# A change to a kernel

A Trainium2 kernel in Tile. Each change is traced through the code before it is run; then its result is given, and at the end why.

## The inputs

From the reference program:

~~~python
kernel_name = 'mk_recurrent_d1_jaxref_r8_7a787b'
_drawn_inputs = setup_inputs
def setup_inputs(seed: int=0):
    np.random.seed(seed)
    _w = jnp.asarray
    def _L0_attn_setup():
        import jax, jax.numpy as jnp
        import numpy as np
        NUM_HEADS = 1
        LN_EPS = 1e-05
        key = jax.random.key(seed)
        ks = jax.random.split(key, 4)
        B, L, D = (8, 512, 128)
        x = jax.random.normal(ks[0], (B, L, D), dtype=jnp.float32)
        qkv_w = jax.random.normal(ks[1], (3 * D, D), dtype=jnp.float32) * np.float32(np.sqrt(1.0 / D))
        qkv_b = jnp.zeros((3 * D,), dtype=jnp.float32)
        proj_w = jax.random.normal(ks[2], (D, D), dtype=jnp.float32) * np.float32(np.sqrt(1.0 / D))
        proj_b = jnp.zeros((D,), dtype=jnp.float32)
        return {'x': x, 'norm_w': jnp.ones((D,), dtype=jnp.float32), 'norm_b': jnp.zeros((D,), dtype=jnp.float32), 'qkv_w': qkv_w, 'qkv_b': qkv_b, 'proj_w': proj_w, 'proj_b': proj_b}
    _L0_attn_in = _L0_attn_setup()
    def _L0_ffn_setup():
        import jax, jax.numpy as jnp
        import numpy as np
        TOP_K = 8
        key = jax.random.key(seed)
        ks = jax.random.split(key, 5)
        B, S, H = (2, 256, 128)
        E, F = (16, 352)
        return {'hidden_states': jax.random.normal(ks[0], (B, S, H), dtype=jnp.float32), 'router_w': jax.random.normal(ks[1], (E, H), dtype=jnp.float32) * (1.0 / np.sqrt(H)), 'gate_w': jax.random.normal(ks[2], (E, F, H), dtype=jnp.float32) * (1.0 / np.sqrt(H)), 'up_w': jax.random.normal(ks[3], (E, F, H), dtype=jnp.float32) * (1.0 / np.sqrt(H)), 'down_w': jax.random.normal(ks[4], (E, H, F), dtype=jnp.float32) * (1.0 / np.sqrt(F))}
    _L0_ffn_in = _L0_ffn_setup()
    _d = {'L0_attn_x': _L0_attn_in['x'], 'L0_attn_norm_w': _L0_attn_in['norm_w'], 'L0_attn_norm_b': _L0_attn_in['norm_b'], 'L0_attn_qkv_w': _L0_attn_in['qkv_w'], 'L0_attn_qkv_b': _L0_attn_in['qkv_b'], 'L0_attn_proj_w': _L0_attn_in['proj_w'], 'L0_attn_proj_b': _L0_attn_in['proj_b'], 'L0_ffn_router_w': _L0_ffn_in['router_w'], 'L0_ffn_gate_w': _L0_ffn_in['gate_w'], 'L0_ffn_up_w': _L0_ffn_in['up_w'], 'L0_ffn_down_w': _L0_ffn_in['down_w']}
    _x0 = _d['L0_attn_x']
    _d['L0_attn_x'] = jax.random.normal(jax.random.fold_in(jax.random.key(seed), 1), (4, 512, 128), dtype=_x0.dtype)
    del _x0
    return _d
def setup_inputs(seed=0):
    import zlib
    import numpy as np
    out = dict(_drawn_inputs(seed))
    spreads = {'L0_attn_norm_w': (1.0, 0.2),
     'L0_attn_norm_b': (0.0, 0.393),
     'L0_attn_qkv_b': (0.0, 0.351),
     'L0_attn_proj_b': (0.0, 0.561)}
    factors = {}
    for name, (base, spread) in spreads.items():
        noise = np.random.default_rng([zlib.crc32(name.encode()), seed]).standard_normal(out[name].shape)
        drawn = base * np.exp(spread * noise) if base else spread * noise
        out[name] = jnp.asarray(drawn.astype(out[name].dtype))
    for name, factor in factors.items():
        out[name] = (out[name] * factor).astype(out[name].dtype)
    return out
~~~

## The kernel

This version passes the check below.

~~~python
from contextlib import ExitStack
import concourse.bass as bass
import concourse.tile as tile
from concourse import mybir
from concourse.bass import ds, ts
from concourse.masks import make_identity
from concourse._compat import with_exitstack
F32 = mybir.dt.float32
F32R = mybir.dt.float32r
I32 = mybir.dt.int32
AF = mybir.ActivationFunctionType
ALU = mybir.AluOpType
AX = mybir.AxisListType
ET = mybir.EngineType
P = 128
TOP_K = 8
EPS = 1e-5
LOWEST = -3.0e38
CAP = 1120
WIN = 96
@with_exitstack
def kernel_body(
    ctx: ExitStack,
    tc: tile.TileContext,
    x: bass.AP,
    w_small: bass.AP,
    cols: bass.AP,
    rows: bass.AP,
    w_exp: bass.AP,
    out: bass.AP,
):
    nc = tc.nc
    B, L, D = x.shape
    E = w_exp.shape[0]
    F = (w_exp.shape[2] - 3 * D) // 2
    NJ = L // P
    NT = B * NJ
    assert D == P and L == 512 and 2 * P < F <= 3 * P and E == 16
    CH = [(c * P, min(P, F - c * P)) for c in range(3)]
    NBS = [(n, min(384, CAP - n)) for n in range(0, CAP, 384)]
    S = list(range(1, E - 1))
    NS = len(S)
    att_scale = 1.0 / float(L) ** 0.5
    const = ctx.enter_context(tc.tile_pool(name="const", bufs=1))
    weights = ctx.enter_context(tc.tile_pool(name="weights", bufs=2))
    tok = ctx.enter_context(tc.tile_pool(name="tok", bufs=1))
    small = ctx.enter_context(tc.tile_pool(name="small", bufs=4))
    work = ctx.enter_context(tc.tile_pool(name="work", bufs=1))
    ffn = ctx.enter_context(tc.tile_pool(name="ffn", bufs=2))
    dram = ctx.enter_context(tc.tile_pool(name="dram", bufs=1, space=bass.MemoryType.DRAM))
    PSUM = bass.MemoryType.PSUM
    ps_t = ctx.enter_context(tc.tile_pool(name="ps_t", bufs=2, space=PSUM))
    ps_g = ctx.enter_context(tc.tile_pool(name="ps_g", bufs=2, space=PSUM))
    ps_u = ctx.enter_context(tc.tile_pool(name="ps_u", bufs=3, space=PSUM))
    ps_y = ctx.enter_context(tc.tile_pool(name="ps_y", bufs=1, space=PSUM))
    raws = {}
    def load_raw(e):
        raws[e] = weights.tile([P, 2 * F + 3 * D], F32, tag="raw", name=f"raw{e}")
        nc.sync.dma_start(raws[e], w_exp[e])
    def load_x(t, b):
        nc.sync.dma_start(t, x[b].rearrange("(j p) d -> p j d", p=P))
        return t
    acc = tok.tile([P, NT, D], F32, tag="acc", name="acc")
    xt = {}
    for b in range(B):
        xt[b] = load_x(acc[:, b * NJ : (b + 1) * NJ, :], b)
        if b == 0:
            load_raw(0)
    ws = const.tile([P, w_small.shape[1]], F32, tag="ws", name="ws")
    nc.scalar.dma_start(ws, w_small)
    cs = const.tile([P, 3], F32, tag="cs", name="cs")
    nc.scalar.dma_start(cs, cols)
    rb = const.tile([P, 5 * D], F32, tag="rb", name="rb")
    nc.scalar.dma_start(rb, rows.to_broadcast([P, 5 * D]))
    w_qk, w_proj, w_v = ws[:, 0 : 2 * D], ws[:, 2 * D : 3 * D], ws[:, 3 * D : 4 * D]
    w_router = ws[:, 4 * D : 4 * D + E]
    norm_w, norm_b, v_b = (cs[:, i : i + 1] for i in range(3))
    proj_bb, norm_wb, norm_bb = (rb[:, ts(i, D)] for i in range(2, 5))
    ident = const.tile([P, P], F32, tag="ident", name="ident")
    make_identity(nc, ident)
    half = const.tile([P, NJ], F32, tag="half", name="half")
    nc.vector.memset(half, -0.5)
    ones = const.tile([P, P], F32, tag="ones", name="ones")
    nc.vector.memset(ones, 1.0)
    ones_r = const.tile([P, P], F32R, tag="ones_r", name="ones_r")
    nc.vector.tensor_copy(ones_r, ones)
    before = const.tile([P, P], F32R, tag="before", name="before")
    nc.gpsimd.affine_select(before, ones, [[1, P]], ALU.is_gt, 0.0, base=0, channel_multiplier=-1)
    place = const.tile([P, WIN], F32, tag="place", name="place")
    nc.gpsimd.iota(place, [[1, WIN]], base=1, channel_multiplier=0, allow_small_or_imprecise_dtypes=True)
    first_row = const.tile([P, E], F32, tag="first_row", name="first_row")
    nc.gpsimd.iota(first_row, [[CAP, E]], base=-CAP, channel_multiplier=0, allow_small_or_imprecise_dtypes=True)
    xn = tok.tile([P, NT, D], F32, tag="xn", name="xn")
    xn_hi = tok.tile([P, NT, D], F32R, tag="xn_hi", name="xn_hi")
    xn_lo = tok.tile([P, NT, D], F32R, tag="xn_lo", name="xn_lo")
    xT_hi = tok.tile([P, NT * P], F32R, tag="xT_hi", name="xT_hi")
    xT_lo = tok.tile([P, NT * P], F32R, tag="xT_lo", name="xT_lo")
    lg = tok.tile([P, NT, E], F32, tag="lg", name="lg")
    mx = tok.tile([P, NT, TOP_K], F32, tag="mx", name="mx")
    sel = tok.tile([P, NT, E], F32R, tag="sel", name="sel")
    dw = tok.tile([P, NT, E], F32, tag="dw", name="dw")
    turn = tok.tile([P, NT, E], F32, tag="turn", name="turn")
    r2 = tok.tile([P, NT], F32, tag="r2", name="r2")
    base_i = tok.tile([1, NT, E], I32, tag="base_i", name="base_i")
    row_i = tok.tile([P, NT, TOP_K], I32, tag="row_i", name="row_i")
    dwk = tok.tile([P, NT, TOP_K], F32, tag="dwk", name="dwk")
    flag_i = tok.tile([1, 1], I32, tag="flag_i", name="flag_i")
    yd = dram.tile([NS * CAP, D], F32, tag="yd", name="yd")
    xg_all = []
    for i in range(4):
        t = tok.tile([P, 2, CAP + WIN], F32R, tag=f"xg{i}", name=f"xg{i}")
        nc.gpsimd.memset(t.bitcast(F32), 0.0)
        xg_all.append(t)
    w_hi, w_lo = {}, {}
    PARTS = [(0, F), (F, F), (2 * F, 3 * D)]
    def split_weights(e, eng):
        w_hi[e] = weights.tile([P, 2 * F + 3 * D], F32R, tag="whi", name=f"whi{e}")
        w_lo[e] = weights.tile([P, 2 * F + 3 * D], F32R, tag="wlo", name=f"wlo{e}")
        for o, n in PARTS:
            nc.scalar.copy(w_hi[e][:, o : o + n], raws[e][:, o : o + n])
            eng.tensor_tensor(w_lo[e][:, o : o + n], raws[e][:, o : o + n], w_hi[e][:, o : o + n], ALU.subtract)
            yield
    wr_hi = const.tile([P, E], F32R, tag="wr_hi", name="wr_hi")
    wr_lo = const.tile([P, E], F32R, tag="wr_lo", name="wr_lo")
    def stats(src, name):
        mv = small.tile([P, NJ, 2], F32, tag="mv", name=f"mv_{name}")
        for j in range(NJ):
            st = small.tile([P, 6], F32, tag="st", name=f"st_{name}_{j}")
            nc.vector.bn_stats(st, src[:, j, :])
            nc.vector.bn_aggr(mv[:, j, :], st)
        return mv
    def rstd_of(dst, mv, name):
        std = small.tile([P, NJ], F32, tag="std", name=f"std_{name}")
        nc.vector.tensor_scalar(std, mv[:, :, 1], EPS, None, ALU.add)
        nc.gpsimd.tensor_tensor(dst, std, half, ALU.pow)
    def prepare(b):
        j0 = b * NJ
        mv = stats(xt[b], f"a{b}")
        rstd = small.tile([P, NJ], F32, tag="rstd", name=f"rstd{b}")
        rstd_of(rstd, mv, f"a{b}")
        for j in range(NJ):
            nc.vector.tensor_scalar(
                xn[:, j0 + j, :], xt[b][:, j, :], mv[:, j, 0:1], rstd[:, j : j + 1], ALU.subtract, ALU.mult
            )
        yield
        ps = ps_t.tile([P, L], F32, tag="t", name=f"ps_x{b}")
        for j in range(NJ):
            nc.tensor.transpose(ps[:, ts(j, P)], xn[:, j0 + j, :], ident)
        hi, lo = xT_hi[:, ts(b, L)], xT_lo[:, ts(b, L)]
        nc.scalar.copy(hi, ps)
        nc.vector.tensor_tensor(lo, ps, hi, ALU.subtract)
        yield
        pl = ps_t.tile([P, NJ, E], F32, tag="t", name=f"ps_l{b}")
        for j in range(NJ):
            jj = ts(j0 + j, P)
            nc.tensor.matmul(pl[:, j, :], xT_hi[:, jj], wr_hi, start=True, stop=False)
            nc.tensor.matmul(pl[:, j, :], xT_hi[:, jj], wr_lo, start=False, stop=False)
            nc.tensor.matmul(pl[:, j, :], xT_lo[:, jj], wr_hi, start=False, stop=True)
        nc.vector.tensor_copy(lg[:, j0 : j0 + NJ, :], pl)
        tok_hi, tok_lo = xn_hi[:, j0 : j0 + NJ, :], xn_lo[:, j0 : j0 + NJ, :]
        nc.scalar.copy(tok_hi, xn[:, j0 : j0 + NJ, :])
        nc.gpsimd.tensor_tensor(tok_lo, xn[:, j0 : j0 + NJ, :], tok_hi, ALU.subtract)
        yield
        rest = work.tile([P, NJ, E], F32, tag="rest", bufs=2, name=f"rest{b}")
        for j in range(NJ):
            nc.vector.max(mx[:, j0 + j, :], lg[:, j0 + j, :])
            nc.vector.match_replace(rest[:, j, :], mx[:, j0 + j, :], lg[:, j0 + j, :], LOWEST)
        nc.vector.tensor_tensor(sel[:, j0 : j0 + NJ, :], rest, lg[:, j0 : j0 + NJ, :], ALU.not_equal)
        yield
    bases = tok.tile([P, NT + 1, E], F32, tag="bases", name="bases")
    def places():
        pt = ps_t.tile([P, NT, E], F32, tag="t", name="ps_turn")
        nc.tensor.matmul(pt, before, sel, start=True, stop=True)
        pb = ps_t.tile([P, NT + 1, E], F32, tag="t", name="ps_base")
        for j in range(NT):
            n = NT - j
            nc.tensor.matmul(
                pb[:, j + 1 :, :],
                ones_r,
                sel[:, j : j + 1, :].to_broadcast([P, n, E]),
                start=(j == 0),
                stop=(j == NT - 1),
            )
        nc.vector.scalar_tensor_tensor(turn, pt, 1.0, sel, ALU.add, ALU.mult)
        nc.vector.memset(bases[:, 0, :], 0.0)
        nc.vector.tensor_copy(bases[:, 1:, :], pb[:, 1:, :])
        nc.vector.tensor_scalar(base_i, bases[0:1, 0:NT, :], float(CAP), None, ALU.min)
        yield
    def routes():
        key = work.tile([P, NT, E], F32, tag="key", name="key")
        nc.vector.tensor_tensor(key, bases[:, 0:NT, :], turn, ALU.add)
        nc.vector.scalar_tensor_tensor(
            key, key, float(CAP), first_row[:, None, :].to_broadcast([P, NT, E]), ALU.min, ALU.add
        )
        nc.vector.tensor_tensor(key, key, sel, ALU.mult)
        yield
        last = work.tile([P, NT, TOP_K], F32, tag="last", name="last")
        for j in range(NT):
            nc.vector.max(last[:, j, :], key[:, j, S[0] : S[-1] + 1])
            if j % 4 == 3:
                yield
        nc.vector.tensor_scalar(row_i, last, -1.0, 0.0, ALU.add, ALU.max)
        yield
        nc.vector.tensor_tensor(dw, lg, mx[:, :, 0:1].to_broadcast([P, NT, E]), ALU.subtract)
        nc.scalar.activation(dw, dw, AF.Exp)
        nc.vector.tensor_tensor(dw, dw, sel, ALU.mult)
        yield
        sm = small.tile([P, NT], F32, tag="sm", name="sm")
        nc.vector.tensor_reduce(sm, dw, AX.X, ALU.add)
        rs = small.tile([P, NT, 1], F32, tag="rs", name="rs")
        nc.vector.reciprocal(rs[:, :, 0], sm)
        nc.vector.tensor_tensor(dw, dw, rs.to_broadcast([P, NT, E]), ALU.mult)
        yield
        for b in range(B):
            j0 = b * NJ
            nc.gpsimd.tensor_tensor(
                acc[:, j0 : j0 + NJ, :],
                acc[:, j0 : j0 + NJ, :],
                dw[:, j0 : j0 + NJ, 0:1].to_broadcast([P, NJ, D]),
                ALU.mult,
            )
        ks, kd = key[:, :, S[0] : S[-1] + 1], dw[:, :, S[0] : S[-1] + 1]
        for r in range(TOP_K):
            eq = work.tile([P, NT, NS], F32, tag="eq", bufs=2, name=f"eq{r}")
            nc.vector.tensor_tensor(eq, ks, last[:, :, r : r + 1].to_broadcast([P, NT, NS]), ALU.is_equal)
            nc.vector.tensor_tensor(eq, eq, kd, ALU.mult)
            nc.vector.tensor_reduce(dwk[:, :, r], eq, AX.X, ALU.add)
            yield
        most = small.tile([1, NT, NS], F32, tag="most", bufs=1, name="most")
        nc.vector.tensor_tensor(
            most, bases[0:1, 1:, S[0] : S[-1] + 1], bases[0:1, 0:NT, S[0] : S[-1] + 1], ALU.subtract
        )
        m2 = small.tile([1, 2], F32, tag="m2", bufs=1, name="m2")
        nc.vector.tensor_reduce(m2[:, 0:1], most.rearrange("p a b -> p (a b)"), AX.X, ALU.max)
        nc.vector.tensor_reduce(m2[:, 1:2], bases[0:1, NT, S[0] : S[-1] + 1], AX.X, ALU.max)
        nc.vector.tensor_scalar(m2[:, 0:1], m2[:, 0:1], float(WIN), None, ALU.is_gt)
        nc.vector.scalar_tensor_tensor(flag_i, m2[:, 1:2], float(CAP), m2[:, 0:1], ALU.is_gt, ALU.max)
        yield
    xg = {}
    def spread(q):
        pair = (2 * q, 2 * q + 1)
        oh = work.tile([P, NT, 2, WIN], F32R, tag="oh", bufs=2, name=f"oh{q}")
        for i in pair:
            xg[i] = xg_all[i % 4]
        e0 = S[pair[0]]
        for j in range(NT):
            if j % 4 == 0:
                nc.vector.tensor_tensor(
                    oh[:, j : j + 4],
                    place[:, None, None, :].to_broadcast([P, 4, 2, WIN]),
                    turn[:, j : j + 4, e0 : e0 + 2, None].to_broadcast([P, 4, 2, WIN]),
                    ALU.is_equal,
                )
            pd = ps_t.tile([P, 2, 2, WIN], F32, tag="t", name=f"pd{q}_{j}")
            nc.tensor.matmul(pd[:, 0], xn_hi[:, j, :], oh[:, j], start=True, stop=True)
            nc.tensor.matmul(pd[:, 1], xn_lo[:, j, :], oh[:, j], start=True, stop=True)
            _, at = nc.values_load_multi_w_load_instructions(
                base_i[0:1, j, e0 : e0 + 2],
                engines=[ET.Activation],
                min_val=0,
                max_val=CAP,
                skip_runtime_bounds_check_because="clamped to CAP",
            )
            for k, i in enumerate(pair):
                nc.scalar.copy(xg[i][:, :, ds(at[k], WIN)], pd[:, :, k, :])
            yield
    wqk = const.tile([P, 2 * D], F32, tag="wqk", name="wqk")
    bqk = const.tile([P, 2 * D], F32, tag="bqk", name="bqk")
    wv = const.tile([P, D], F32, tag="wv", name="wv")
    bv = const.tile([P, P], F32, tag="bv", name="bv")
    def attention_weights():
        nc.vector.tensor_scalar(wqk, w_qk, norm_w, None, ALU.mult)
        nbc = work.tile([P, P], F32, tag="nbc", name="nbc")
        nc.vector.tensor_copy(nbc, norm_b.to_broadcast([P, P]))
        pb = ps_t.tile([P, 2 * D], F32, tag="t", name="ps_bqk")
        nc.tensor.matmul(pb, nbc, w_qk, start=True, stop=True)
        nc.vector.tensor_tensor(bqk, pb, rb[:, 0 : 2 * D], ALU.add)
        yield
        nc.vector.tensor_tensor(wv, w_v, norm_wb, ALU.mult)
        m = small.tile([P, 1], F32, tag="wvm", name="wvm")
        nc.vector.tensor_reduce(m, wv, AX.X, ALU.add)
        nc.vector.tensor_scalar(m, m, 1.0 / D, None, ALU.mult)
        nc.vector.tensor_scalar(wv, wv, m, None, ALU.subtract)
        t = work.tile([P, D], F32, tag="wvb", name="wvb")
        nc.vector.tensor_tensor(t, w_v, norm_bb, ALU.mult)
        vb = small.tile([P, 1], F32, tag="vb", name="vb")
        nc.vector.tensor_reduce(vb, t, AX.X, ALU.add)
        nc.vector.tensor_tensor(vb, vb, v_b, ALU.add)
        nc.vector.tensor_copy(bv, vb.to_broadcast([P, P]))
        yield
    def attention(b):
        j0 = b * NJ
        xb = xn[:, j0 : j0 + NJ, :]
        mv = stats(xb, f"b{b}")
        rstd_of(r2[:, j0 : j0 + NJ], mv, f"b{b}")
        xh = work.tile([P, NJ, D + 2], F32, tag="xh", name=f"xh{b}")
        nc.vector.memset(xh[:, :, D:], 1.0)
        yield
        for j in range(NJ):
            nc.vector.tensor_scalar(
                xh[:, j, 0:D], xb[:, j, :], mv[:, j, 0:1], r2[:, j0 + j : j0 + j + 1], ALU.subtract, ALU.mult
            )
        pg = ps_t.tile([P, D + 2], F32, tag="t", name=f"ps_gram{b}")
        for j in range(NJ):
            nc.tensor.matmul(pg, xh[:, j, 0:D], xh[:, j, :], start=(j == 0), stop=(j == NJ - 1))
        gram = work.tile([P, D + 2], F32, tag="gram", name=f"gram{b}")
        nc.vector.tensor_copy(gram, pg)
        yield
        sx = gram[:, D : D + 1]
        pk = ps_t.tile([P, D], F32, tag="t", name=f"ps_k{b}")
        nc.tensor.matmul(pk, gram[:, 0:D], wqk[:, D:], start=True, stop=True)
        pz = ps_t.tile([1, D], F32, tag="t", name=f"ps_z{b}")
        nc.tensor.matmul(pz, sx, wqk[:, D:], start=True, stop=True)
        gk = work.tile([P, D], F32, tag="gk", name=f"gk{b}")
        nc.vector.scalar_tensor_tensor(gk, bqk[:, D:], sx, pk, ALU.mult, ALU.add)
        z = work.tile([1, D], F32, tag="z", name=f"z{b}")
        nc.vector.scalar_tensor_tensor(z, bqk[0:1, D:], float(L), pz, ALU.mult, ALU.add)
        yield
        pa = ps_t.tile([P, D], F32, tag="t", name=f"ps_a{b}")
        nc.tensor.matmul(pa, wqk[:, 0:D], gk, start=True, stop=False)
        nc.tensor.matmul(pa, bqk[0:1, 0:D], z, start=False, stop=True)
        amax = small.tile([P, 1], F32, tag="amax", name=f"amax{b}")
        nc.vector.tensor_reduce(amax, pa, AX.X, ALU.max)
        nmax = small.tile([P, 1], F32, tag="nmax", name=f"nmax{b}")
        nc.vector.tensor_scalar(nmax, amax, -att_scale, None, ALU.mult)
        asum = small.tile([P, 1], F32, tag="asum", name=f"asum{b}")
        aw = work.tile([P, D], F32, tag="aw", name=f"aw{b}")
        nc.scalar.activation(aw, pa, AF.Exp, bias=nmax, scale=att_scale, accum_out=asum)
        arec = small.tile([P, 1], F32, tag="arec", name=f"arec{b}")
        nc.vector.reciprocal(arec, asum)
        nc.vector.tensor_scalar(aw, aw, arec, None, ALU.mult)
        yield
        pm = ps_t.tile([P, D], F32, tag="t", name=f"ps_m{b}")
        nc.tensor.matmul(pm, aw, w_proj, start=True, stop=True)
        m1 = work.tile([P, D], F32, tag="m1", name=f"m1{b}")
        nc.vector.tensor_copy(m1, pm)
        yield
        pn = ps_t.tile([P, 2, D], F32, tag="t", name=f"ps_n{b}")
        nc.tensor.matmul(pn[:, 0], wv, m1, start=True, stop=True)
        nc.tensor.matmul(pn[:, 1], bv, m1, start=True, stop=True)
        m_hi = work.tile([P, D], F32R, tag="m_hi", name=f"m_hi{b}")
        m_lo = work.tile([P, D], F32R, tag="m_lo", name=f"m_lo{b}")
        nc.scalar.copy(m_hi, pn[:, 0])
        nc.vector.tensor_tensor(m_lo, pn[:, 0], m_hi, ALU.subtract)
        bo = work.tile([P, D], F32, tag="bo", name=f"bo{b}")
        nc.vector.tensor_tensor(bo, pn[:, 1], proj_bb, ALU.add)
        nc.gpsimd.tensor_tensor(xb, xb, bo[:, None, :].to_broadcast([P, NJ, D]), ALU.add)
        yield
        po = ps_t.tile([P, NJ, D], F32, tag="t", name=f"ps_s{b}")
        for j in range(NJ):
            jj = ts(j0 + j, P)
            nc.tensor.matmul(po[:, j, :], xT_hi[:, jj], m_hi, start=True, stop=False)
            nc.tensor.matmul(po[:, j, :], xT_hi[:, jj], m_lo, start=False, stop=False)
            nc.tensor.matmul(po[:, j, :], xT_lo[:, jj], m_hi, start=False, stop=True)
        for j in range(NJ):
            nc.vector.scalar_tensor_tensor(
                xb[:, j, :], po[:, j, :], r2[:, j0 + j : j0 + j + 1], xb[:, j, :], ALU.mult, ALU.add
            )
        yield
    def up(e, c, hi, lo, n, name):
        o, k = CH[c]
        def product(ps, o):
            nc.tensor.matmul(ps, w_hi[e][:, o : o + k], hi, start=True, stop=False)
            nc.tensor.matmul(ps, w_lo[e][:, o : o + k], hi, start=False, stop=False)
            nc.tensor.matmul(ps, w_hi[e][:, o : o + k], lo, start=False, stop=True)
        pg = ps_g.tile([P, L], F32, tag="g", name=f"pg{name}")[:k, :n]
        product(pg, o)
        pu = ps_u.tile([P, L], F32, tag="u", name=f"pu{name}")[:k, :n]
        product(pu, F + o)
        sg = ffn.tile([P, L], F32, tag="sg", name=f"sg{name}")[:k, :n]
        nc.scalar.activation(sg, pg, AF.Silu)
        nc.vector.tensor_tensor(pu, sg, pu, ALU.mult)
        hhi = ffn.tile([P, L], F32R, tag=f"hhi{c}", name=f"hhi{name}")[:k, :n]
        hlo = ffn.tile([P, L], F32R, tag=f"hlo{c}", name=f"hlo{name}")[:k, :n]
        def finish():
            nc.scalar.copy(hhi, pu)
            nc.vector.tensor_tensor(hlo, pu, hhi, ALU.subtract)
        return hhi, hlo, finish
    def down(ps, e, hs, q, m):
        k = 0
        for c, (hhi, hlo) in enumerate(hs):
            o, n = 2 * F + c * D, CH[c][1]
            whi, wlo = w_hi[e][:n, o : o + D], w_lo[e][:n, o : o + D]
            for a, w in ((hhi, whi), (hhi, wlo), (hlo, whi)):
                nc.tensor.matmul(ps, a[:, q : q + m], w, start=(k == 0), stop=(k == 8))
                k += 1
    def pull(gen, n=1):
        for _ in range(n):
            if next(gen, "end") == "end":
                return False
        return True
    def drain(gen):
        for _ in gen:
            pass
    def chain(*gens):
        for g in gens:
            yield from g
    lagged = []
    def flush(n=1):
        for _ in range(n):
            if lagged:
                lagged.pop(0)()
    def dense(e, between, first):
        for b in range(B):
            hs = []
            for c in range(3):
                between(b, c)
                flush(2)
                hhi, hlo, finish = up(e, c, xT_hi[:, ts(b, L)], xT_lo[:, ts(b, L)], L, f"d{e}_{b}_{c}")
                finish()
                hs.append((hhi, hlo))
            py = ps_y.tile([P, NJ, D], F32, tag="y", name=f"py{e}_{b}")
            def piece(j, py=py, hs=hs, b=b):
                down(py[:, j, :], e, hs, j * P, P)
                jj = b * NJ + j
                if first:
                    if j == NJ - 1:
                        nc.scalar.copy(acc[:, b * NJ : b * NJ + NJ, :], py)
                else:
                    nc.vector.scalar_tensor_tensor(
                        acc[:, jj, :], py[:, j, :], dw[:, jj, e : e + 1], acc[:, jj, :], ALU.mult, ALU.add
                    )
                    if j == NJ - 1:
                        finish_batch(b)
            if b == 0:
                lagged.append(lambda: None)
                lagged.append(lambda: None)
            for j in range(NJ):
                lagged.append(lambda j=j, piece=piece: piece(j))
    def routed(i, between):
        e = S[i]
        for nb, (n0, n) in enumerate(NBS):
            hs = []
            for c in range(3):
                flush()
                hi, lo = xg[i][:, 0, n0 : n0 + n], xg[i][:, 1, n0 : n0 + n]
                hhi, hlo, finish = up(e, c, hi, lo, n, f"{i}_{nb}_{c}")
                between(nb, c)
                finish()
                hs.append((hhi, hlo))
            py = ps_y.tile([P, NJ, D], F32, tag="y", name=f"py{i}_{nb}")
            qs = [(q, min(P, n - q)) for q in range(0, n, P)]
            def piece(k, py=py, hs=hs, qs=qs, n0=n0, nb=nb):
                q, m = qs[k]
                down(py[:m, k, :], e, hs, q, m)
                if k == len(qs) - 1:
                    ys = ffn.tile([P, 3, D], F32, tag="ys", name=f"ys{i}_{nb}")
                    full = sum(m == P for _, m in qs)
                    r0 = i * CAP + n0
                    nc.scalar.copy(ys[:, 0:full, :], py[:, 0:full, :])
                    nc.sync.dma_start(
                        yd[r0 : r0 + full * P, :].rearrange("(q p) d -> p q d", p=P), ys[:, 0:full, :]
                    )
                    if full < len(qs):
                        m = qs[-1][1]
                        nc.scalar.copy(ys[:m, full, :], py[:m, full, :])
                        nc.sync.dma_start(yd[r0 + full * P : r0 + full * P + m, :], ys[:m, full, :])
                    if nb == len(NBS) - 1:
                        done.append(i)
            if i == 0 and nb == 0:
                lagged.append(lambda: None)
            for k in range(len(qs)):
                lagged.append(lambda k=k, piece=piece: piece(k))
    done = []
    fetched = []
    def fetches():
        for r in reversed(range(TOP_K)):
            for j in range(NT):
                while len(done) < NS - r:
                    yield False
                g = ffn.tile([P, D], F32, tag="fetched", bufs=8, name=f"f{r}_{j}")
                nc.gpsimd.indirect_dma_start(
                    g[:], None, yd[0 : (NS - r) * CAP, :], bass.IndirectOffsetOnAxis(ap=row_i[:, j, r : r + 1], axis=0)
                )
                fetched.append((g, r, j))
                yield True
    def add_fetched(n, keep):
        for _ in range(n):
            if len(fetched) > keep:
                g, r, j = fetched.pop(0)
                nc.vector.scalar_tensor_tensor(acc[:, j, :], g, dwk[:, j, r : r + 1], acc[:, j, :], ALU.mult, ALU.add)
    def finish_batch(b):
        pass
    def epilogue(b):
        j0 = b * NJ
        xb = load_x(work.tile([P, NJ, D], F32, tag="x", bufs=2, name=f"x{b}"), b)
        g = acc[:, j0 : j0 + NJ, :]
        nc.scalar.activation(g, g, AF.Silu)
        nc.vector.tensor_tensor(g, g, xn[:, j0 : j0 + NJ, :], ALU.mult)
        nc.vector.tensor_tensor(g, g, xb, ALU.add)
        nc.sync.dma_start(out[b].rearrange("(j p) d -> p j d", p=P), g)
    prep = [prepare(b) for b in range(B)]
    pull(prep[0])
    nc.vector.tensor_copy(wr_hi, w_router)
    nc.vector.tensor_tensor(wr_lo, w_router, wr_hi, ALU.subtract)
    drain(split_weights(0, nc.gpsimd))
    pull(prep[0])
    pull(prep[1])
    load_raw(S[0])
    load_raw(S[1])
    route = chain(*prep, places(), spread(0), routes())
    def between_first(b, c):
        if c == 0:
            drain(prep[b])
            if b + 1 < B:
                pull(prep[b + 1], 2)
        else:
            pull(route, 1)
    dense(0, between_first, True)
    ws0 = split_weights(S[0], nc.gpsimd)
    drain(ws0)
    flush(10)
    drain(route)
    attn = chain(attention_weights(), *[attention(b) for b in range(B)])
    fetch = fetches()
    def between_routed(i, nb, c):
        slot = nb * 3 + c
        if slot < 8 or i % 2 == 0:
            pull(spreading)
        if slot == 0 and i + 2 <= NS:
            load_raw(S[i] + 2)
        if slot in (2, 4, 6):
            pull(preparing)
        if slot in (1, 3, 5, 7):
            pull(attn)
        for _ in range(2):
            pull(fetch)
        add_fetched(2, 6)
    spreading = None
    for i in range(NS):
        if i % 2 == 0:
            q = i // 2 + 1
            spreading = spread(q) if 2 * q < NS else iter(())
        e = S[i]
        preparing = split_weights(e + 1, nc.gpsimd if i < 7 else nc.vector)
        routed(i, lambda nb, c, i=i: between_routed(i, nb, c))
        drain(preparing)
        if i % 2 == 1:
            drain(spreading)
    drain(attn)
    flush(1)
    def between_last(b, c):
        for _ in range(2):
            pull(fetch)
        add_fetched(2, 6)
    dense(E - 1, between_last, False)
    flush(10)
    drain(fetch)
    add_fetched(1000, 0)
    for b in range(B):
        epilogue(b)
def kernel(**inputs):
    import numpy as np
    import concourse.bacc as bacc
    from concourse.bass_utils import run_bass_kernel_spmd
    a = {k: np.asarray(v) for k, v in inputs.items()}
    x = a["L0_attn_x"]
    D = x.shape[2]
    qkv_w, qkv_b = a["L0_attn_qkv_w"], a["L0_attn_qkv_b"]
    norm_w, norm_b = a["L0_attn_norm_w"], a["L0_attn_norm_b"]
    E, F, _ = a["L0_ffn_gate_w"].shape
    down = np.zeros((E, 3 * P, D), x.dtype)
    down[:, :F] = a["L0_ffn_down_w"].transpose(0, 2, 1)
    arrays = {
        "in_x": x,
        "in_w_small": np.concatenate(
            [qkv_w[: 2 * D].T, a["L0_attn_proj_w"].T, qkv_w[2 * D :], a["L0_ffn_router_w"].T], axis=1
        ),
        "in_cols": np.stack([norm_w, norm_b, qkv_b[2 * D :]], axis=1),
        "in_rows": np.concatenate([qkv_b[: 2 * D], a["L0_attn_proj_b"], norm_w, norm_b]).reshape(1, -1),
        "in_w_exp": np.concatenate(
            [
                a["L0_ffn_gate_w"].transpose(0, 2, 1),
                a["L0_ffn_up_w"].transpose(0, 2, 1),
                down.reshape(E, 3, P, D).transpose(0, 2, 1, 3).reshape(E, P, 3 * D),
            ],
            axis=2,
        ),
    }
    arrays = {k: np.ascontiguousarray(v) for k, v in arrays.items()}
    nc = bacc.Bacc("TRN2", target_bir_lowering=False, num_devices=1)
    args = [
        nc.dram_tensor(k, v.shape, mybir.dt.from_np(v.dtype), kind="ExternalInput").ap() for k, v in arrays.items()
    ]
    args.append(nc.dram_tensor("out_0", x.shape, mybir.dt.from_np(x.dtype), kind="ExternalOutput").ap())
    with tile.TileContext(nc) as tc:
        kernel_body(tc, *args)
    r = run_bass_kernel_spmd(nc, [arrays], core_ids=[0])
    return r.results[0]["out_0"]
~~~

## The check

Each version is built for the chip and then run in the instruction-level simulator with its race detector on. The run must end, and the outputs must be finite and agree with the reference within bounds. A version can fail by a data race, a semaphore race, a deadlock, NaN or inf, wrong values, a read of memory that it has not written, or a refusal by the build. The simulator fills memory that was never written with NaN and refuses most reads of bytes that still belong to an earlier tile. Tile gives a tile its slot at its first write; tiles of one tag take their slots in the order in which the code first writes them, while other ready work may be reordered; a deadlock over slots is found when the kernel is built.

## Change 1, to the kernel above

~~~diff
--- before.py
+++ after.py
@@ -49,9 +49,9 @@
     ffn = ctx.enter_context(tc.tile_pool(name="ffn", bufs=2))
     dram = ctx.enter_context(tc.tile_pool(name="dram", bufs=1, space=bass.MemoryType.DRAM))
     PSUM = bass.MemoryType.PSUM
-    ps_t = ctx.enter_context(tc.tile_pool(name="ps_t", bufs=2, space=PSUM))
+    ps_t = ctx.enter_context(tc.tile_pool(name="ps_t", bufs=3, space=PSUM))
     ps_g = ctx.enter_context(tc.tile_pool(name="ps_g", bufs=2, space=PSUM))
-    ps_u = ctx.enter_context(tc.tile_pool(name="ps_u", bufs=3, space=PSUM))
+    ps_u = ctx.enter_context(tc.tile_pool(name="ps_u", bufs=2, space=PSUM))
     ps_y = ctx.enter_context(tc.tile_pool(name="ps_y", bufs=1, space=PSUM))
     raws = {}
     def load_raw(e):
@@ -202,9 +202,11 @@
         nc.vector.tensor_scalar(row_i, last, -1.0, 0.0, ALU.add, ALU.max)
         yield
         nc.vector.tensor_tensor(dw, lg, mx[:, :, 0:1].to_broadcast([P, NT, E]), ALU.subtract)
-        nc.scalar.activation(dw, dw, AF.Exp)
+        yield
+        routes.key, routes.last = key, last
+    def route_weights():
+        key, last = routes.key, routes.last
         nc.vector.tensor_tensor(dw, dw, sel, ALU.mult)
-        yield
         sm = small.tile([P, NT], F32, tag="sm", name="sm")
         nc.vector.tensor_reduce(sm, dw, AX.X, ALU.add)
         rs = small.tile([P, NT, 1], F32, tag="rs", name="rs")
@@ -288,102 +290,88 @@
         nc.vector.tensor_tensor(vb, vb, v_b, ALU.add)
         nc.vector.tensor_copy(bv, vb.to_broadcast([P, P]))
         yield
-    def attention(b):
-        j0 = b * NJ
-        xb = xn[:, j0 : j0 + NJ, :]
-        mv = stats(xb, f"b{b}")
-        rstd_of(r2[:, j0 : j0 + NJ], mv, f"b{b}")
-        xh = work.tile([P, NJ, D + 2], F32, tag="xh", name=f"xh{b}")
-        nc.vector.memset(xh[:, :, D:], 1.0)
-        yield
-        for j in range(NJ):
-            nc.vector.tensor_scalar(
-                xh[:, j, 0:D], xb[:, j, :], mv[:, j, 0:1], r2[:, j0 + j : j0 + j + 1], ALU.subtract, ALU.mult
-            )
-        pg = ps_t.tile([P, D + 2], F32, tag="t", name=f"ps_gram{b}")
-        for j in range(NJ):
-            nc.tensor.matmul(pg, xh[:, j, 0:D], xh[:, j, :], start=(j == 0), stop=(j == NJ - 1))
-        gram = work.tile([P, D + 2], F32, tag="gram", name=f"gram{b}")
-        nc.vector.tensor_copy(gram, pg)
-        yield
-        sx = gram[:, D : D + 1]
-        pk = ps_t.tile([P, D], F32, tag="t", name=f"ps_k{b}")
-        nc.tensor.matmul(pk, gram[:, 0:D], wqk[:, D:], start=True, stop=True)
-        pz = ps_t.tile([1, D], F32, tag="t", name=f"ps_z{b}")
-        nc.tensor.matmul(pz, sx, wqk[:, D:], start=True, stop=True)
-        gk = work.tile([P, D], F32, tag="gk", name=f"gk{b}")
-        nc.vector.scalar_tensor_tensor(gk, bqk[:, D:], sx, pk, ALU.mult, ALU.add)
-        z = work.tile([1, D], F32, tag="z", name=f"z{b}")
-        nc.vector.scalar_tensor_tensor(z, bqk[0:1, D:], float(L), pz, ALU.mult, ALU.add)
-        yield
-        pa = ps_t.tile([P, D], F32, tag="t", name=f"ps_a{b}")
+    def attention():
+        gk = work.tile([P, B, D], F32, tag="gk", name="gk")
+        z = work.tile([1, B, D], F32, tag="z", name="z")
+        for b in range(B):
+            j0 = b * NJ
+            xb = xn[:, j0 : j0 + NJ, :]
+            mv = stats(xb, f"b{b}")
+            rstd_of(r2[:, j0 : j0 + NJ], mv, f"b{b}")
+            xh = work.tile([P, NJ, D + 2], F32, tag="xh", name=f"xh{b}")
+            nc.vector.memset(xh[:, :, D:], 1.0)
+            yield
+            for j in range(NJ):
+                nc.vector.tensor_scalar(
+                    xh[:, j, 0:D], xb[:, j, :], mv[:, j, 0:1], r2[:, j0 + j : j0 + j + 1], ALU.subtract, ALU.mult
+                )
+            yield
+            pg = ps_t.tile([P, D + 2], F32, tag="t", name=f"ps_gram{b}")
+            for j in range(NJ):
+                nc.tensor.matmul(pg, xh[:, j, 0:D], xh[:, j, :], start=(j == 0), stop=(j == NJ - 1))
+            gram = work.tile([P, D + 2], F32, tag="gram", name=f"gram{b}")
+            nc.vector.tensor_copy(gram, pg)
+            yield
+            sx = gram[:, D : D + 1]
+            pk = ps_t.tile([P, 2, D], F32, tag="t", name=f"ps_k{b}")
+            nc.tensor.matmul(pk[:, 0], gram[:, 0:D], wqk[:, D:], start=True, stop=True)
+            nc.tensor.matmul(pk[0:1, 1], sx, wqk[:, D:], start=True, stop=True)
+            nc.vector.scalar_tensor_tensor(gk[:, b, :], bqk[:, D:], sx, pk[:, 0], ALU.mult, ALU.add)
+            nc.vector.scalar_tensor_tensor(z[:, b, :], bqk[0:1, D:], float(L), pk[0:1, 1], ALU.mult, ALU.add)
+            yield
+        pa = ps_t.tile([P, B, D], F32, tag="t", name="ps_a")
         nc.tensor.matmul(pa, wqk[:, 0:D], gk, start=True, stop=False)
         nc.tensor.matmul(pa, bqk[0:1, 0:D], z, start=False, stop=True)
-        amax = small.tile([P, 1], F32, tag="amax", name=f"amax{b}")
+        amax = small.tile([P, B], F32, tag="amax", name="amax")
         nc.vector.tensor_reduce(amax, pa, AX.X, ALU.max)
-        nmax = small.tile([P, 1], F32, tag="nmax", name=f"nmax{b}")
+        nmax = small.tile([P, B], F32, tag="nmax", name="nmax")
         nc.vector.tensor_scalar(nmax, amax, -att_scale, None, ALU.mult)
-        asum = small.tile([P, 1], F32, tag="asum", name=f"asum{b}")
-        aw = work.tile([P, D], F32, tag="aw", name=f"aw{b}")
-        nc.scalar.activation(aw, pa, AF.Exp, bias=nmax, scale=att_scale, accum_out=asum)
-        arec = small.tile([P, 1], F32, tag="arec", name=f"arec{b}")
-        nc.vector.reciprocal(arec, asum)
-        nc.vector.tensor_scalar(aw, aw, arec, None, ALU.mult)
-        yield
-        pm = ps_t.tile([P, D], F32, tag="t", name=f"ps_m{b}")
-        nc.tensor.matmul(pm, aw, w_proj, start=True, stop=True)
-        m1 = work.tile([P, D], F32, tag="m1", name=f"m1{b}")
+        yield
+        asum = small.tile([P, B, 1], F32, tag="asum", name="asum")
+        aw = work.tile([P, B, D], F32, tag="aw", name="aw")
+        for b in range(B):
+            nc.scalar.activation(
+                aw[:, b, :], pa[:, b, :], AF.Exp, bias=nmax[:, b : b + 1], scale=att_scale, accum_out=asum[:, b, :]
+            )
+        nc.scalar.activation(dw, dw, AF.Exp)
+        arec = small.tile([P, B, 1], F32, tag="arec", name="arec")
+        nc.vector.reciprocal(arec[:, :, 0], asum[:, :, 0])
+        nc.vector.tensor_tensor(aw, aw, arec.to_broadcast([P, B, D]), ALU.mult)
+        yield
+        pm = ps_t.tile([P, B, D], F32, tag="t", name="ps_m")
+        for b in range(B):
+            nc.tensor.matmul(pm[:, b, :], aw[:, b, :], w_proj, start=True, stop=True)
+        m1 = work.tile([P, B, D], F32, tag="gk", name="m1")
         nc.vector.tensor_copy(m1, pm)
         yield
-        pn = ps_t.tile([P, 2, D], F32, tag="t", name=f"ps_n{b}")
-        nc.tensor.matmul(pn[:, 0], wv, m1, start=True, stop=True)
-        nc.tensor.matmul(pn[:, 1], bv, m1, start=True, stop=True)
-        m_hi = work.tile([P, D], F32R, tag="m_hi", name=f"m_hi{b}")
-        m_lo = work.tile([P, D], F32R, tag="m_lo", name=f"m_lo{b}")
-        nc.scalar.copy(m_hi, pn[:, 0])
-        nc.vector.tensor_tensor(m_lo, pn[:, 0], m_hi, ALU.subtract)
-        bo = work.tile([P, D], F32, tag="bo", name=f"bo{b}")
-        nc.vector.tensor_tensor(bo, pn[:, 1], proj_bb, ALU.add)
-        nc.gpsimd.tensor_tensor(xb, xb, bo[:, None, :].to_broadcast([P, NJ, D]), ALU.add)
-        yield
-        po = ps_t.tile([P, NJ, D], F32, tag="t", name=f"ps_s{b}")
-        for j in range(NJ):
-            jj = ts(j0 + j, P)
-            nc.tensor.matmul(po[:, j, :], xT_hi[:, jj], m_hi, start=True, stop=False)
-            nc.tensor.matmul(po[:, j, :], xT_hi[:, jj], m_lo, start=False, stop=False)
-            nc.tensor.matmul(po[:, j, :], xT_lo[:, jj], m_hi, start=False, stop=True)
-        for j in range(NJ):
-            nc.vector.scalar_tensor_tensor(
-                xb[:, j, :], po[:, j, :], r2[:, j0 + j : j0 + j + 1], xb[:, j, :], ALU.mult, ALU.add
-            )
-        yield
-    def up(e, c, hi, lo, n, name):
-        o, k = CH[c]
-        def product(ps, o):
-            nc.tensor.matmul(ps, w_hi[e][:, o : o + k], hi, start=True, stop=False)
-            nc.tensor.matmul(ps, w_lo[e][:, o : o + k], hi, start=False, stop=False)
-            nc.tensor.matmul(ps, w_hi[e][:, o : o + k], lo, start=False, stop=True)
-        pg = ps_g.tile([P, L], F32, tag="g", name=f"pg{name}")[:k, :n]
-        product(pg, o)
-        pu = ps_u.tile([P, L], F32, tag="u", name=f"pu{name}")[:k, :n]
-        product(pu, F + o)
-        sg = ffn.tile([P, L], F32, tag="sg", name=f"sg{name}")[:k, :n]
-        nc.scalar.activation(sg, pg, AF.Silu)
-        nc.vector.tensor_tensor(pu, sg, pu, ALU.mult)
-        hhi = ffn.tile([P, L], F32R, tag=f"hhi{c}", name=f"hhi{name}")[:k, :n]
-        hlo = ffn.tile([P, L], F32R, tag=f"hlo{c}", name=f"hlo{name}")[:k, :n]
-        def finish():
-            nc.scalar.copy(hhi, pu)
-            nc.vector.tensor_tensor(hlo, pu, hhi, ALU.subtract)
-        return hhi, hlo, finish
-    def down(ps, e, hs, q, m):
-        k = 0
-        for c, (hhi, hlo) in enumerate(hs):
-            o, n = 2 * F + c * D, CH[c][1]
-            whi, wlo = w_hi[e][:n, o : o + D], w_lo[e][:n, o : o + D]
-            for a, w in ((hhi, whi), (hhi, wlo), (hlo, whi)):
-                nc.tensor.matmul(ps, a[:, q : q + m], w, start=(k == 0), stop=(k == 8))
-                k += 1
+        pn = ps_t.tile([P, B, D], F32, tag="t", name="ps_n")
+        nc.tensor.matmul(pn, wv, m1, start=True, stop=True)
+        m_hi = work.tile([P, B, D], F32R, tag="m_hi", name="m_hi")
+        m_lo = work.tile([P, B, D], F32R, tag="m_lo", name="m_lo")
+        nc.scalar.copy(m_hi, pn)
+        nc.vector.tensor_tensor(m_lo, pn, m_hi, ALU.subtract)
+        yield
+        pn = ps_t.tile([P, B, D], F32, tag="t", name="ps_nb")
+        nc.tensor.matmul(pn, bv, m1, start=True, stop=True)
+        bo = work.tile([P, B, D], F32, tag="aw", name="bo")
+        nc.vector.tensor_tensor(bo, pn, proj_bb[:, None, :].to_broadcast([P, B, D]), ALU.add)
+        yield
+        for b in range(B):
+            j0 = b * NJ
+            xb = xn[:, j0 : j0 + NJ, :]
+            nc.gpsimd.tensor_tensor(xb, xb, bo[:, b : b + 1, :].to_broadcast([P, NJ, D]), ALU.add)
+            yield
+            po = ps_t.tile([P, NJ, D], F32, tag="t", name=f"ps_s{b}")
+            for j in range(NJ):
+                jj = ts(j0 + j, P)
+                nc.tensor.matmul(po[:, j, :], xT_hi[:, jj], m_hi[:, b, :], start=True, stop=False)
+                nc.tensor.matmul(po[:, j, :], xT_hi[:, jj], m_lo[:, b, :], start=False, stop=False)
+                nc.tensor.matmul(po[:, j, :], xT_lo[:, jj], m_hi[:, b, :], start=False, stop=True)
+            for j in range(NJ):
+                nc.vector.scalar_tensor_tensor(
+                    xb[:, j, :], po[:, j, :], r2[:, j0 + j : j0 + j + 1], xb[:, j, :], ALU.mult, ALU.add
+                )
+            yield
     def pull(gen, n=1):
         for _ in range(n):
             if next(gen, "end") == "end":
@@ -395,72 +383,114 @@
     def chain(*gens):
         for g in gens:
             yield from g
-    lagged = []
-    def flush(n=1):
-        for _ in range(n):
-            if lagged:
-                lagged.pop(0)()
+    LAG = 2
+    finish = []
+    downs = []
+    turns = []
+    def slot(e, c, hi, lo, n, name, py, sink, between):
+        o, k = CH[c]
+        def product(ps, o):
+            nc.tensor.matmul(ps, w_hi[e][:, o : o + k], hi, start=True, stop=False)
+            nc.tensor.matmul(ps, w_lo[e][:, o : o + k], hi, start=False, stop=False)
+            nc.tensor.matmul(ps, w_hi[e][:, o : o + k], lo, start=False, stop=True)
+        if len(downs) >= LAG:
+            downs.pop(0)()
+        pg = ps_g.tile([P, L], F32, tag="g", name=f"pg{name}")[:k, :n]
+        product(pg, o)
+        pu = ps_u.tile([P, L], F32, tag="u", name=f"pu{name}")[:k, :n]
+        product(pu, F + o)
+        for f in (finish, turns):
+            while f:
+                f.pop(0)()
+        between()
+        sg = ffn.tile([P, L], F32, tag="sg", name=f"sg{name}")[:k, :n]
+        nc.scalar.activation(sg, pg, AF.Silu)
+        nc.vector.tensor_tensor(pu, sg, pu, ALU.mult)
+        hhi = ffn.tile([P, L], F32R, tag="hhi", bufs=LAG + 1, name=f"hhi{name}")[:k, :n]
+        hlo = ffn.tile([P, L], F32R, tag="hlo", bufs=LAG + 1, name=f"hlo{name}")[:k, :n]
+        def split():
+            nc.scalar.copy(hhi, pu)
+            nc.vector.tensor_tensor(hlo, pu, hhi, ALU.subtract)
+        def down():
+            o = 2 * F + c * D
+            whi, wlo = w_hi[e][:k, o : o + D], w_lo[e][:k, o : o + D]
+            nc.tensor.matmul(py, whi, hhi, start=(c == 0), stop=False)
+            nc.tensor.matmul(py, wlo, hhi, start=False, stop=False)
+            nc.tensor.matmul(py, whi, hlo, start=False, stop=(c == 2))
+            if c == 2:
+                yt = ffn.tile([P, L], F32, tag="yt", bufs=2, name=f"yt{name}")[:, :n]
+                nc.scalar.copy(yt, py)
+                turns.append(lambda: sink(yt))
+        finish.append(split)
+        downs.append(down)
+    def flush_slots():
+        while finish or downs or turns:
+            while finish:
+                finish.pop(0)()
+            if downs:
+                downs.pop(0)()
+            while turns:
+                turns.pop(0)()
+    def turned(yt, n, name):
+        pt = ps_t.tile([P, NJ, D], F32, tag="t", name=f"pt{name}")
+        for k, q in enumerate(range(0, n, P)):
+            m = min(P, n - q)
+            nc.tensor.transpose(pt[:m, k, :], yt[:, q : q + m], ident)
+        return pt
     def dense(e, between, first):
         for b in range(B):
-            hs = []
+            py = ps_y.tile([P, L], F32, tag="y", name=f"py{e}_{b}")
+            def sink(yt, b=b):
+                j0 = b * NJ
+                pt = turned(yt, L, f"d{e}_{b}")
+                if first:
+                    nc.scalar.copy(acc[:, j0 : j0 + NJ, :], pt)
+                    return
+                for j in range(NJ):
+                    nc.vector.scalar_tensor_tensor(
+                        acc[:, j0 + j, :], pt[:, j, :], dw[:, j0 + j, e : e + 1], acc[:, j0 + j, :], ALU.mult, ALU.add
+                    )
             for c in range(3):
-                between(b, c)
-                flush(2)
-                hhi, hlo, finish = up(e, c, xT_hi[:, ts(b, L)], xT_lo[:, ts(b, L)], L, f"d{e}_{b}_{c}")
-                finish()
-                hs.append((hhi, hlo))
-            py = ps_y.tile([P, NJ, D], F32, tag="y", name=f"py{e}_{b}")
-            def piece(j, py=py, hs=hs, b=b):
-                down(py[:, j, :], e, hs, j * P, P)
-                jj = b * NJ + j
-                if first:
-                    if j == NJ - 1:
-                        nc.scalar.copy(acc[:, b * NJ : b * NJ + NJ, :], py)
-                else:
-                    nc.vector.scalar_tensor_tensor(
-                        acc[:, jj, :], py[:, j, :], dw[:, jj, e : e + 1], acc[:, jj, :], ALU.mult, ALU.add
-                    )
-                    if j == NJ - 1:
-                        finish_batch(b)
-            if b == 0:
-                lagged.append(lambda: None)
-                lagged.append(lambda: None)
-            for j in range(NJ):
-                lagged.append(lambda j=j, piece=piece: piece(j))
+                slot(
+                    e,
+                    c,
+                    xT_hi[:, ts(b, L)],
+                    xT_lo[:, ts(b, L)],
+                    L,
+                    f"d{e}_{b}_{c}",
+                    py,
+                    sink,
+                    lambda: between(b, c),
+                )
     def routed(i, between):
         e = S[i]
         for nb, (n0, n) in enumerate(NBS):
-            hs = []
+            py = ps_y.tile([P, L], F32, tag="y", name=f"py{i}_{nb}")[:, :n]
+            def sink(yt, nb=nb, n0=n0, n=n):
+                pt = turned(yt, n, f"{i}_{nb}")
+                ys = ffn.tile([P, 3, D], F32, tag="ys", name=f"ys{i}_{nb}")
+                full, m = divmod(n, P)
+                r0 = i * CAP + n0
+                r1 = r0 + full * P
+                nc.scalar.copy(ys[:, 0:full, :], pt[:, 0:full, :])
+                nc.sync.dma_start(yd[r0:r1, :].rearrange("(q p) d -> p q d", p=P), ys[:, 0:full, :])
+                if m:
+                    nc.scalar.copy(ys[:m, full, :], pt[:m, full, :])
+                    nc.sync.dma_start(yd[r1 : r1 + m, :], ys[:m, full, :])
+                if nb == len(NBS) - 1:
+                    done.append(i)
             for c in range(3):
-                flush()
-                hi, lo = xg[i][:, 0, n0 : n0 + n], xg[i][:, 1, n0 : n0 + n]
-                hhi, hlo, finish = up(e, c, hi, lo, n, f"{i}_{nb}_{c}")
-                between(nb, c)
-                finish()
-                hs.append((hhi, hlo))
-            py = ps_y.tile([P, NJ, D], F32, tag="y", name=f"py{i}_{nb}")
-            qs = [(q, min(P, n - q)) for q in range(0, n, P)]
-            def piece(k, py=py, hs=hs, qs=qs, n0=n0, nb=nb):
-                q, m = qs[k]
-                down(py[:m, k, :], e, hs, q, m)
-                if k == len(qs) - 1:
-                    ys = ffn.tile([P, 3, D], F32, tag="ys", name=f"ys{i}_{nb}")
-                    full = sum(m == P for _, m in qs)
-                    r0 = i * CAP + n0
-                    nc.scalar.copy(ys[:, 0:full, :], py[:, 0:full, :])
-                    nc.sync.dma_start(
-                        yd[r0 : r0 + full * P, :].rearrange("(q p) d -> p q d", p=P), ys[:, 0:full, :]
-                    )
-                    if full < len(qs):
-                        m = qs[-1][1]
-                        nc.scalar.copy(ys[:m, full, :], py[:m, full, :])
-                        nc.sync.dma_start(yd[r0 + full * P : r0 + full * P + m, :], ys[:m, full, :])
-                    if nb == len(NBS) - 1:
-                        done.append(i)
-            if i == 0 and nb == 0:
-                lagged.append(lambda: None)
-            for k in range(len(qs)):
-                lagged.append(lambda k=k, piece=piece: piece(k))
+                slot(
+                    e,
+                    c,
+                    xg[i][:, 0, n0 : n0 + n],
+                    xg[i][:, 1, n0 : n0 + n],
+                    n,
+                    f"{i}_{nb}_{c}",
+                    py,
+                    sink,
+                    lambda: between(nb, c),
+                )
     done = []
     fetched = []
     def fetches():
@@ -479,8 +509,6 @@
             if len(fetched) > keep:
                 g, r, j = fetched.pop(0)
                 nc.vector.scalar_tensor_tensor(acc[:, j, :], g, dwk[:, j, r : r + 1], acc[:, j, :], ALU.mult, ALU.add)
-    def finish_batch(b):
-        pass
     def epilogue(b):
         j0 = b * NJ
         xb = load_x(work.tile([P, NJ, D], F32, tag="x", bufs=2, name=f"x{b}"), b)
@@ -498,7 +526,7 @@
     pull(prep[1])
     load_raw(S[0])
     load_raw(S[1])
-    route = chain(*prep, places(), spread(0), routes())
+    route = chain(*prep, places(), spread(0))
     def between_first(b, c):
         if c == 0:
             drain(prep[b])
@@ -507,21 +535,19 @@
         else:
             pull(route, 1)
     dense(0, between_first, True)
-    ws0 = split_weights(S[0], nc.gpsimd)
-    drain(ws0)
-    flush(10)
+    drain(split_weights(S[0], nc.gpsimd))
     drain(route)
-    attn = chain(attention_weights(), *[attention(b) for b in range(B)])
+    attn = chain(routes(), attention_weights(), attention(), route_weights())
     fetch = fetches()
     def between_routed(i, nb, c):
-        slot = nb * 3 + c
-        if slot < 8 or i % 2 == 0:
+        k = nb * 3 + c
+        if k < 8 or i % 2 == 0:
             pull(spreading)
-        if slot == 0 and i + 2 <= NS:
+        if k == 0 and i + 2 <= NS:
             load_raw(S[i] + 2)
-        if slot in (2, 4, 6):
+        if k in (2, 4, 6):
             pull(preparing)
-        if slot in (1, 3, 5, 7):
+        if k in (1, 3, 5, 7):
             pull(attn)
         for _ in range(2):
             pull(fetch)
@@ -538,13 +564,12 @@
         if i % 2 == 1:
             drain(spreading)
     drain(attn)
-    flush(1)
     def between_last(b, c):
         for _ in range(2):
             pull(fetch)
         add_fetched(2, 6)
     dense(E - 1, between_last, False)
-    flush(10)
+    flush_slots()
     drain(fetch)
     add_fetched(1000, 0)
     for b in range(B):
~~~

### Trace

1. The hunks, in order.
   - PSUM pools: `ps_t` 2→3 and `ps_u` 3→2. `ps_g` stays 2 and `ps_y` stays 1.
   - `routes()` now stops after `dw = lg - mx0`. Its second half becomes `route_weights()`, which covers the `dw` normalisation, the `acc` scaling, `dwk` and `flag_i`.
   - `attention(b)` becomes one batched `attention()` with [P, B, D] tiles `gk`, `z`, `aw`, `m_hi`, `m_lo`. `m1` takes tag `gk` and `bo` takes tag `aw`. The `Exp` of `dw` moves inside it.
   - `up`/`down`/`lagged` become `slot`, with queues `downs`, `finish`, `turns` and LAG = 2. `hhi`/`hlo` have one tag each with 3 buffers, and `yt` is new with 2.
   - `py` is now transposed ([D, tokens]), and `turned` transposes it back through `ps_t`.
   - `finish_batch` is removed.
   - `route` loses `routes()`, and `attn = chain(routes(), attention_weights(), attention(), route_weights())`.
   - `slot` is renamed `k` in `between_routed`, and `flush(...)` becomes `flush_slots()`.

2. PSUM space. 3 + 2 + 2 + 1 = 8 banks, and the Trainium skill's page "PSUM — Partial Sum Buffer" gives 8 banks of 2 KiB. The largest new tiles, `pa`, `pm` and `pn`, are 4·128·4 = 2048 bytes, one bank each. This fits.

3. SBUF.
   - In `work`, seven tags of 512 B become five of 2048 B, so +6656 B.
   - In `ffn`, `hhi0..2` and `hlo0..2` at 2 buffers of 2 KiB were 24 KiB. Now 2 tags × 3 × 2 KiB = 12 KiB plus `yt` at 4 KiB, so −8 KiB.
   - The net falls, so space closes.

4. Slot pipeline, PSUM side. Slot s writes `pg(s)` and `pu(s)`, then runs `split(s-1)`.
   - Does `pu` with 2 buffers deadlock? `pu(s+2)` needs `pu(s)` released, and its last readers are in `split(s)`, emitted in slot s+1. Closed.
   - `hhi(s)` is first written in slot s+1 and read by `down(s)`, popped at the start of slot s+2. Three buffers suffice.
   - `py`: the next group's first `down` (c = 0) follows `nc.scalar.copy(yt, py)` of the previous group, so one bank suffices.

5. Accumulation into `py`. c = 0 starts with `start=(c == 0)`, c = 2 ends with `stop=(c == 2)`. No other group is in that bank, so no `first_mm` clears a live partial sum. The operands are [k, D] stationary and [k, n] moving, k = 128, 128, 96, which match. In `pk`, the second group's start clears bits after `pk[:, 0]` is already complete, and a start clears bits and not data by that same PSUM page.

6. Weights. `w_hi` has 2 buffers. During expert i, `split_weights(e + 1)` starts at k = 2 and takes the slot of e−1. The last `down` of e−1 is popped at slot 1 of expert i, before that. For i = 0 the same holds for expert 0's dense downs. Closed.

7. Batched attention.
   - `m1` reuses `gk` after `pa` has read it, and `bo` reuses `aw` after `pm` has read it.
   - `pa` spans one yield between `nmax` and the three-dimensional `aw` loop. Its release depends only on `nmax` and the Exps, none of which needs a new `ps_t` slot.
   - `pa` takes 512 columns from a K = 128 and a K = 1 matmul, which is legal.
   - `pn` is read by ScalarE and VectorE before its release.

8. `routes()` and `row_i`. Who writes `row_i` before the fetches? The yields in `routes()` are: key (1), four in the `last` loop (2 to 5), `row_i` (6), `dw` (7). `attn` is pulled at k in 1, 3, 5, 7, so 4 times per expert, and pull 6 falls in expert i = 1. The first fetch needs `len(done) >= 7`. Closed for `row_i`.

9. `dwk` is written only in `route_weights()`. At which pull?
   - `routes()` uses 7 pulls and `attention_weights()` pulls 8 and 9.
   - `attention()` yields four times per batch, pulls 10 to 25. Next come `nmax` 26, Exp 27, `m1` 28, `m_hi` 29, `bo` 30, and two per batch, 31 to 38.
   - `route_weights()`: normalisation 39, then `nc.gpsimd.tensor_tensor(acc...)` and `dwk[:, :, 0]` at 40, with r = 1..7 at 41 to 47 and the flag at 48.
   - Pull 47 is in expert i = (47 − 1)//4 = 11.

10. When is `dwk` first read? `fetches()` begins with r = 7 and waits for `len(done) < NS - r`, i.e. 7 entries.
    - Expert 6's last `down` (nb = 2, c = 2) is popped at slot 1 of i = 7. It appends to `turns`, the sink runs in that same slot, and `done` reaches 7 before `between()`.
    - Two pulls of `fetch` per slot then give `fetched` lengths 2 (k=1), 4 (k=2), 6 (k=3), 8 (k=4).
    - `add_fetched(2, 6)` pops two at k = 4.
    - It emits `nc.vector.scalar_tensor_tensor(acc[:, j, :], g, dwk[:, j, r : r + 1], ...)` for r = 7, j = 0 and 1.

11. Pulls of `attn` by that point: 7·4 = 28, plus k = 1 and k = 3 of i = 7, so 30. The generator stands at `bo`. `dwk[:, :, 7]` comes at pull 47, seventeen pulls later, and no column of `dwk` has been written. A miscount of a few pulls does not matter. Does anything else write it? `dwk = tok.tile(...)` has no memset. Before the change, `drain(route)` ran all of `routes()` ahead of expert 1. The tracker can only order a read after a write already emitted, and here none has been. The tile has not even received its slot.

12. A second fault on the same path. `acc` is to be scaled by `dw[..., 0:1]` at pull 40 (i = 9), but the r = 7 contributions, and some r = 6 ones, are already added from i = 7. Those would be scaled by expert 0's weight, giving wrong finite values even if `dwk` held data. `dw` itself reaches its final value only at pull 39; its dense reader at expert 15 comes after `drain(attn)` and is fine.

13. Ranking. The read of `dwk` in expert 7 precedes every write of it in the emitted program, on every schedule, and so comes first. The scaling of `acc` follows. NaN in `acc` would be a consequence of the same read if it were let through. The forecast is a read of memory never written.

Verdict before the run: it reads memory that it has not written, or goes out of bounds (chance of passing: 3 in 100).

### Result

The version read memory that it had not written, or went out of bounds.

~~~text
RuntimeError: Attempt to read data for sbuf tensor dwk_130 (id: 31) accessed memory that's uninitialized
~~~

## Trying a fix

Steps 9 to 11 already found this fault: `dwk_130` is the `dwk` tile whose columns step 9 puts at pulls 40 to 47, against the 30 pulls of step 11. The order fault of step 12 shares that cause, the rate of `pull(attn)`, so one denser rate must cure both.

~~~diff
--- before.py
+++ after.py
@@ -548,5 +548,5 @@
         if k in (2, 4, 6):
             pull(preparing)
-        if k in (1, 3, 5, 7):
+        if k > 0:
             pull(attn)
         for _ in range(2):
~~~

Eight pulls per expert put the scaling of `acc` and `dwk[:, :, 0]` at pull 40, the end of i = 4, and `dwk[:, :, 7]` at pull 47, k = 7 of i = 5. Both precede the first add at i = 7, k = 4. No tile is added. The denser interleaving of `ps_t` tiles could expose a slot or ordering fault, but every `pa` reader needs no later `ps_t` slot, so that weighs little. Chance of passing: 85 in 100.

The patched version passed the check.

The run confirms that the patched lines pass the check in the simulator; the patched version was not run on a chip. The patch cures the fault, since it moves the writes and the scaling ahead of the first add. It gives up the spacing of `attn` over odd slots up to i = 11. "must cure both" is too strong: a `drain(attn)` before i = 7, at the old rate, would also emit these writes and the scaling before the first add (untested).

## Why change 1 failed

The rule comes from the code and its tracker: a read emitted before its producer has nothing to wait on. Before the change, `drain(route)` ran all of `routes()` ahead of the routed experts, so no add could overtake it. A chip (not run) would multiply by stale SBUF bytes and later scale already added rows of `acc`, so it would be harmed.

The trace in hindsight. The forecast was right. Steps 9 to 11 decided it, and their counts hold.

Step 1 gives `z` a wrong shape: it is [1, B, D], which changes nothing in the counts. Step 12 undercounts in "some r = 6 ones": by pull 40 (k = 7 of i = 9), 10 + 16 + 12 = 38 additions are emitted. These are all sixteen of r = 7, all sixteen of r = 6 and six of r = 5. Its fault is real but masked here (not run). The patched version lacks it: pull 40 falls at k = 8 of i = 4, before any fetch.

The passing run also supports the closures on PSUM slots, SBUF space and weight buffers in steps 2 to 7. No step rested on left-out lines.

To carry over. When work is moved from a fully drained generator into one pulled a few times per iteration, count the yields up to each write and compare that pull number with the iteration of the first consumer, including accumulators that the moved work scales.
